# A change to a kernel

A Trainium2 kernel in raw Bass for eight cores. Each change is traced through the code before it is run; then its result is given, and at the end why.

## The inputs

From the reference program:

~~~python
kernel_name = 'mk_recurrent_d1_jaxref_1024_f14e6c'
~~~

The reference program's inputs, by name, type and shape, before any split over the cores:

~~~text
L0_attn_x: float32 [4, 4096, 1024]
L0_attn_Wq: float32 [1024, 1024]
L0_attn_bq: float32 [1024]
L0_attn_Wk: float32 [1024, 1024]
L0_attn_bk: float32 [1024]
L0_attn_Wv: float32 [1024, 1024]
L0_attn_bv: float32 [1024]
L0_attn_Wo: float32 [1024, 1024]
L0_attn_norm_w: float32 [64]
L0_ffn_gate_w: float32 [8, 1024]
L0_ffn_gate_b: float32 [8]
L0_ffn_expert_w: float32 [8, 1024, 1024]
L0_ffn_expert_b: float32 [8, 1024]
~~~

## The kernel

This version passes the check below. Parts that the changes do not touch are left out, as marked.

~~~python
import numpy as np
import ml_dtypes
import concourse.bass as bass
import concourse.mybir as mybir
from concourse.bass_utils import run_bass_kernel_spmd
from contextlib import ExitStack
F32 = mybir.dt.float32
BF16 = mybir.dt.bfloat16
U32 = mybir.dt.uint32
AF = mybir.ActivationFunctionType
ALU = mybir.AluOpType
AX = mybir.AxisListType
# ... lines 13 to 19 left out
ROWS_IN = 12
# ... lines 21 to 33 left out
def build_program(cfg):
    nc = bass.Bass("TRN2", target_bir_lowering=False)
    S, D, KI, C2, RC = cfg["S"], cfg["D"], cfg["KI"], cfg["C2"], cfg["RC"]
    SO, RCO, NE, NQG = cfg["SO"], cfg["RCO"], cfg["NE"], cfg["NQG"]
    NG = S // 512
    NGO = SO // 512
    NTILE = (2 * SO + 127 * NE) // 128
    dt = nc.dram_tensor
    x_d = dt("x", [S, D], F32, kind="ExternalInput")
# ... lines 43 to 61 left out
    s0_d = dt("slots0", [NTILE * 128, 2], U32, kind="ExternalInput")
# ... lines 63 to 66 left out
    slot_d = dt("slots", [NTILE * 128, 2], U32)
    y_d = dt("yslots", [NTILE * 128, D], F32)
    out_d = dt("out", [SO, D], F32, kind="ExternalOutput")
# ... lines 70 to 91 left out
    for n in range(NQ):
        qg = units[n][0]
        for kn in range(8 * (qg + 1)):
            j, par = kn // 2, kn % 2
            p = j - 4 * qg
            shapes.append((n, kn, j // 4 * 2048 + par * 512 + j % 4 * 128,
                           max(0, 128 * p), p >= 0 and par == 0))
    NST = len(shapes)
    NB = NST // 2
# ... lines 101 to 104 left out
    start_of = {first[n] // 2: n for n in range(NQ)}
    z_of = {(end[n] - 1 + LAG) // 2: n for n in range(NQ)}
    load_of = [n // 2 if n < 2 * C2 else n - C2 for n in range(NQ)]
    NL = 3 * C2
    kv_groups = [2 + ld // C2 for ld in range(NL)]
    kv_base = [0, 0, 4096, 8192, 12288, 0, 4096, 8192, *[0, 8192] * 8]
    def kv_after(ld):
        before = [m for m in range(1, ld)
                  if kv_base[m] < kv_base[ld] + 2048 * kv_groups[ld] and
                  kv_base[ld] < kv_base[m] + 2048 * kv_groups[m]]
        return max(n for n in range(NQ) if load_of[n] == max(before))
    chunks = [("T", 0, 0)]
    for k in range(NTILE):
        chunks.append(("H", k, 0))
        if k + 1 < NTILE:
            chunks.append(("T", k + 1, 0))
        chunks.append(("H", k, 1))
    NLAST = len(chunks)
    chunks += [("B", rc, half) for rc in range(ROWS_IN) for half in range(2)]
    NBIAS = len(chunks)
    for rc in range(ROWS_IN):
        chunks += [("O", rc, 0), ("O", rc, 1)]
        if rc >= 4 and rc + 8 < RCO:
            chunks += [("B", rc + 8, 0), ("B", rc + 8, 1)]
    NCH = len(chunks)
    biases = [ch[1:] for ch in chunks if ch[0] == "B"]
    chunk_no = {ch: c for c, ch in enumerate(chunks)}
    pieces = []
    for c in range(NCH):
        if chunks[c][0] == "B":
            pieces.append((c, 0, 1, True))
        elif chunks[c][0] == "T":
            pieces.append((c, 0, KI, True))
        else:
            pieces += [(c, 0, 3, False), (c, 3, 6, False), (c, 6, KI, True)]
    NP = len(pieces)
    stage = [(p[0] >= NLAST) + (p[0] >= NBIAS) for p in pieces]
    windows = [(CH_FROM, CH_TO), (B_FROM, B_TO), (O_FROM, O_TO)]
    def plan():
        pe = act = dve = pool = 0.0
        ready, freed, av_end, z_end = {}, {}, {}, {}
        who, z_who, chunk_who = [], {}, {}
        slot, held, ch_bank, xsT_at = [], [None] * 7, {}, {}
        def free_at(j):
            return freed.get(held[j], 0.0)
        def pairs_left(taken, now):
# ... lines 151 to 162 left out
        at = [([], []) for _ in range(NB + LAG // 2)]
        done = 0
        credit, left, todo = [0.0] * 3, [], []
        for s, (lo, hi) in enumerate(windows):
            left.append(2 * (hi - lo))
            todo.append(sum(t == s for t in stage))
        def fill(b, half, until):
# ... lines 170 to 175 left out
            while done < NP and stage[done] == s and (
                    credit[s] >= 1 or (pe + 0.1 < until and credit[s] > -2)):
                c, lo, hi, ends = pieces[done]
                kind, k, part = chunks[c]
# ... lines 180 to 191 left out
                at[b][half].append(done)
# ... lines 193 to 195 left out
                if ends:
                    by_a = max(act, pe + 0.3) + (1.02 if kind == "T" else 0.69)
                    by_v = max(dve, pe + 0.3) + (0.69 if kind == "T" else 0.75)
                    chunk_who[c] = "A" if by_a < by_v and kind != "O" else "V"
# ... lines 200 to 207 left out
                    if kind == "O" and part == 0:
                        act += 1.02
        for b in range(NB + LAG // 2):
            if b < NB:
                for i in (2 * b, 2 * b + 1):
# ... lines 213 to 216 left out
                    slot.append((j, held[j], held[k]))
# ... lines 218 to 220 left out
                    go = max(pe + 0.33, av_end.get(i - NPAT, 0.0))
# ... lines 222 to 227 left out
                    if mask and i < 2 * CH_FROM and masked < by_v + 0.4:
                        who.append("P")
                        act, pool = by_a, masked
                        freed["S", i], ready[i] = by_a + 0.1, masked + 0.1
                    elif mask or by_v < by_a:
                        who.append("V")
                        dve = by_v
                        freed["S", i], ready[i] = copied + 0.1, by_v + 0.1
                    else:
                        who.append("A")
                        act = by_a
                        freed["S", i] = ready[i] = by_a + 0.1
            if 2 * b >= LAG:
                i = 2 * b - LAG
                n, kn = shapes[i][:2]
                need = max(ready[i], z_end.get(n - 1, 0.0) if kn == 0 else 0.0)
# ... lines 244 to 252 left out
                    if by_a < by_v:
                        act, z_who[z_of[b]] = by_a, "A"
                    else:
                        dve, z_who[z_of[b]] = by_v, "V"
                fill(b, 1, sorted(free_at(j) for j in range(7))[1])
        assert done == NP
        return (who, slot, z_who, chunk_who, at, held, ch_bank,
                [free_at(j) for j in range(7)])
    (who_of, slot, z_who, ch_who, piece_at, last_held, ch_bank,
     last_free) = plan()
    steps = [shapes[i] + (who_of[i],) for i in range(NST)]
    chunk_at = [tuple([pieces[j][0] for j in half if pieces[j][3]]
                      for half in piece_at[b]) for b in range(len(piece_at))]
    group_of = {c: b for b in range(len(chunk_at))
                for half in chunk_at[b] for c in half}
    assert len(group_of) == NCH
    z_at = {n: b for b, n in z_of.items()}
    first_y = group_of[NLAST - 1] + 1
    NZ = (NQG - 1) * C2
    assert first_y < z_at[NZ] and group_of[NLAST] >= first_y
    silu_at = {}
    for rc in range(ROWS_IN):
        silu_at.setdefault(group_of[chunk_no[("O", rc, 0)]], []).append(rc + 2)
    for rc in range(2):
# ... lines 277 to 295 stand in the diff
    n_masked = np.cumsum([s[5] == "P" for s in steps])
    n_own_sq = np.cumsum([s[5] == "V" for s in steps])
    ended = [c for at in chunk_at for half in at for c in half]
    ch_no = {c: 1 + sum(ch_who[d] == ch_who[c] for d in ended[:i])
             for i, c in enumerate(ended)}
    es = ExitStack()
    sem = lambda name: es.enter_context(nc.semaphore(name))
    with es:
        def sbt(name, cols, dtp):
            return es.enter_context(
                nc.sbuf_tensor("s_" + name, [128, cols], dtp))
        we = [sbt(f"we{j}", NE * 512, BF16) for j in range(2 * KI)]
        sb2 = sbt("sb2", 33824, BF16)
        ident = sbt("ident", 128, BF16)
        ones4 = sbt("ones4", 132, BF16)
        masks = sbt("masks", 128, BF16)
        rtab = sbt("rtab", 128, F32)
        tokid = sbt("tokid", 4 * RCO, U32)
        st_rs = sbt("st_rs", RC, F32)
        st_nb = sbt("st_nb", RC, F32)
# ... lines 316 to 327 left out
        sidx = sbt("sidx", 2 * NTILE, U32)
        tex = sbt("tex", NTILE, U32)
# ... lines 330 to 354 left out
        XE = f32(sb2, 25088, NTILE * NE)
# ... lines 356 to 361 left out
        TX = f32(sb2, 26576, NTILE)
# ... lines 363 to 371 left out
        y1 = [f32(we[i // 2], 2048 * (i % 2), 1024) for i in range(12)] * 2
# ... lines 373 to 376 left out
        yo = [f32(we[12 + i // 2], 2048 * (i % 2), 1024) for i in range(4)]
        xc = [f32(we[14 + i // 2], 2048 * (i % 2), 1024) for i in range(4)]
        xnr = [f32(sb2, 27680 + 2048 * i, 1024) for i in range(2)]
# ... lines 380 to 414 left out
        s_vout = [sem(f"v_stored{i}") for i in range(3)]
        s_lg, s_le, s_rt, s_ge, s_rm = (
            sem(n) for n in ("logits", "logits_out", "routed", "gate_exp",
                             "prefix"))
        s_zf, s_sca, s_sid = sem("slots_set"), sem("slots"), sem("ld_slots")
        s_z0, s_az = sem("zeros"), sem("sums_zeroed")
        s_gT, s_gt = sem("gate_turned"), sem("gate_T")
        s_kv = [sem(f"ld_kv{i}") for i in range(C2)]
        s_qT = [sem(f"ld_q{i}") for i in range(4)]
        s_sc, s_act, s_cpy, s_own, s_av = (
            sem(n) for n in ("scores", "act_sq", "dve_cp", "dve_sq", "av"))
        s_zc, s_pm = sem("z_copied"), sem("masked")
        s_zout = [sem(f"z_stored{i}") for i in range(2)]
        s_xg = [sem(f"ld_xs{i}") for i in range(2)]
        s_mt, s_mh = sem("xs_turned"), sem("half_tile")
        s_mb, s_mo = sem("bias_tile"), sem("o_half")
        s_g1 = [sem(f"ld_first{i}") for i in range(12)]
        s_g2 = [sem(f"ld_second{i}") for i in range(12)]
        s_ca, s_cv = sem("chunk_out_act"), sem("chunk_out_dve")
# ... lines 434 to 442 stand in the diff
        s_out = [sem(f"out{i}") for i in range(4)]
        def gate_of(k):
            return sidx[:, :].bitcast(F32)[:, 2 * k + 1:2 * k + 2]
        def both_heads(t, off):
            return t.rearrange("p (u q) -> p u q", u=2)[:, :, off:512]
        def last_tile(g):
            return max(n for n in range(NT) if tiles[n][0] == g)
        def load_x(E, rc):
            if rc >= 8:
                E.wait_ge(s_xn, rc - 7)
            E.dma_start(out=xbuf[rc % 8],
                        in_=x_d[rc * 128:(rc + 1) * 128, :]
                        ).then_inc(s_x[rc % 8], 16)
        def load_rope(E, g):
            if g >= 2:
                E.wait_ge(s_rot, 4 * int(n_kq[last_tile(g - 2)]))
            E.dma_start(
                out=rope[g % 2].rearrange("p (j r) -> p j r", j=4),
                in_=rope_d[:, :, g * 512:(g + 1) * 512].rearrange(
# ... lines 462 to 501 left out
        def store_rows(E, k):
            for half in range(2):
                wait_chunk(E, chunk_no["H", k, half])
            E.dma_start(out=y_d[k * 128:(k + 1) * 128, :], in_=yst[k % 2]
                        ).then_inc(s_yo[k % 2], 16)
        def z_place(E, n):
            qg, w = units[n]
            if n < NZ:
                if n >= 2:
                    E.wait_ge(s_zout[n % 2], 16 * (n // 2))
                return zst[n % 2]
            E.wait_ge(s_mh, 2 * NTILE)
            return zall[w][:, qg * 512:(qg + 1) * 512]
        def wait_pat_free(E, i):
            if i >= NPAT:
                E.wait_ge(s_av, i - NPAT + 1)
            elif i == NPAT - 1:
                E.wait_ge(s_vm, 2 * RC)
        def wait_row_free(E, k):
            if k >= 2:
                E.wait_ge(s_yo[k % 2], 16 * (k // 2))
            elif k == 0:
                E.wait_ge(s_vout[2], 16 * (RC // 2 // 3))
            else:
# ... lines 526 to 532 stand in the diff
            return y1[rc][:, half * 512:(half + 1) * 512]
        def wait_chunk(E, c):
            if ch_who[c] == "A":
                E.wait_ge(s_ca, ch_no[c])
            else:
                E.wait_ge(s_cv, ch_no[c])
        def wait_bank(E, before):
            if before is None:
                return
            kind, i = before
            if kind == "C":
                wait_chunk(E, i)
            elif steps[i][5] != "V":
                E.wait_ge(s_act, int(n_act[i]))
            else:
                E.wait_ge(s_cpy, int(n_cpy[i]))
        def load_z(E, w):
            for i in range(2):
                E.wait_ge(s_zout[i], 16 * (NZ // 2))
            E.dma_start(out=zall[w][:, 0:NZ // C2 * 512],
                        in_=zsp_d[w, :, 0:NZ // C2 * 512]
# ... lines 554 to 560 stand in the diff
        def sync_program(E):
            load_x(E, 0)
            E.dma_start(out=ident[:, :], in_=id_d[:, :]).then_inc(s_id, 16)
            for rc in range(1, 4):
                load_x(E, rc)
            E.dma_start(out=ones4[:, :], in_=o4_d[:, :]).then_inc(s_const, 16)
            E.dma_start(out=bqT[:, :], in_=bqT_d[:, :]).then_inc(s_const, 16)
            E.dma_start(out=bkT[:, :], in_=bkT_d[:, :]).then_inc(s_const, 16)
            E.dma_start(out=nw4[:, :], in_=nw_d[:, :]).then_inc(s_const, 16)
            load_rope(E, 0)
            E.dma_start(out=bv_bc, in_=bv_d[:, :]).then_inc(s_bv, 16)
            E.dma_start(out=gb_bc[:, :], in_=gb_d[:, :]).then_inc(s_bv, 16)
            for rc in range(4, 8):
                load_x(E, rc)
            load_rope(E, 1)
            E.dma_start(out=masks[:, :], in_=mk_d[:, :]).then_inc(s_mk, 16)
            E.dma_start(
                out=rmat[:, :].rearrange("p (c q) -> p c q", c=2),
                in_=rm_d.rearrange("c p q -> p c q")
            ).then_inc(s_rc, 16)
# ... lines 581 to 587 left out
            for n in range(NT):
# ... lines 589 to 591 left out
                if kind != "V":
# ... lines 593 to 597 left out
                    to = (kv_d[g % NGO, 2 * q:2 * q + 2, :, g // NGO, :]
                          if kind == "K" else
                          qsp_d[2 * q:2 * q + 2, :, g * 512:(g + 1) * 512])
                    E.dma_start(
                        out=to.rearrange("c (i e) r -> (c i) e r", e=2),
# ... lines 603 to 621 left out
                        E.wait_ge(s_tr, RC)
                        load_kv(E, 1)
                        E.wait_ge(s_var, NKQ)
                        E.wait_ge(s_kst[0], 16 * (NKQ // 4))
                        load_kv(E, 2)
                    if g + 1 < NGO:
                        store_xn(E, 4 * g + 4 + q)
                    if q == 3 and g + 2 < NG:
                        load_rope(E, g + 2)
                    if g == NG - 2 and q == 3:
                        E.wait_ge(s_sca, 16 * 2 * RCO)
                        E.dma_start(
                            out=sidx[:, :].rearrange("p (k o) -> p k o", o=2),
                            in_=slot_d.rearrange("(k p) o -> p k o", p=128)
                        ).then_inc(s_sid, 16)
            for i in range(1, 4):
                E.wait_ge(s_kst[i], 16 * (NKQ // 4))
            E.wait_ge(s_vout[1], 16 * (RC // 2 // 3))
            load_kv(E, 3)
# ... lines 641 to 646 stand in the diff
                if b - 1 in start_of and start_of[b - 1] >= 1:
                    n = start_of[b - 1]
                    if n + 3 < NQ:
                        load_q(E, n + 3)
                for ld in range(C2 // 2 + 1, NL):
                    if z_at[kv_after(ld)] + 1 == b:
                        load_kv(E, ld)
# ... lines 654 to 665 stand in the diff
                    E.dma_start(
                        out=out_d[rc * 128:(rc + 1) * 128,
                                  half * 512:(half + 1) * 512],
                        in_=yo[rc % 4][:, half * 512:(half + 1) * 512]
                    ).then_inc(s_lout[half], 16)
            for i in range(4):
                E.wait_ge(s_out[i], 16 * (ROWS_IN // 4))
            for half in range(2):
                E.wait_ge(s_lout[half], 16 * (RCO - ROWS_IN))
        def pe_transposes(E, rc):
            E.wait_ge(s_xn, rc + 1)
            if rc >= 1:
                E.wait_ge(s_xnT, rc)
            for ki in range(KI):
                mm = E.transpose(pbt[:, ki * 128:(ki + 1) * 128],
                                 xnbf[rc % 4][:, ki * 128:(ki + 1) * 128],
                                 ident[:, :])
            mm.then_inc(s_tr, 1)
        def pe_slot_free(E, n):
# ... lines 685 to 827 left out
        def pe_bias(E, c):
            rc, half = chunks[c][1:]
# ... lines 830 to 833 left out
        def o_matmul(E, to, rc, half, hp):
            return E.matmul(to, zall[hp][:, rc * 128:(rc + 1) * 128],
                            woT[hp][:, half * 512:half * 512 + 512],
                            start=(hp == 0), stop=(hp == C2 - 1))
        def pe_out(E, c, lo, hi):
            rc, half = chunks[c][1:]
# ... lines 840 to 848 left out
        def pe_turn(E, c):
            k = chunks[c][1]
            E.wait_ge(s_xg[k % 2], 16 * (k // 2 + 1))
            wait_bank(E, ch_bank[c][1])
            to = bank(ch_bank[c][0]).bitcast(BF16)
            for ki in range(KI):
                mm = E.transpose(to[:, ki * 128:(ki + 1) * 128],
# ... lines 856 to 858 left out
        def pe_half(E, c, lo, hi, te):
            kind, k, half = chunks[c]
            at = [E.to_reg(te * 2 + WE_BASE + 8192 * (half * KI + ki))
                  for ki in range(lo, hi)]
            if lo == 0:
                wait_bank(E, ch_bank[c][1])
                wait_chunk(E, chunk_no["T", k, 0])
# ... lines 866 to 871 left out
            if hi == KI:
                mm.then_inc(s_mh, 1)
        def tensor_program(E):
# ... lines 875 to 914 left out
            def pe_pieces(todo):
                for j in todo:
                    c, lo, hi, ends = pieces[j]
                    kind, k, half = chunks[c]
                    if kind == "B":
                        pe_bias(E, c)
                    elif kind == "O":
# ... lines 922 to 932 left out
            for b in range(len(chunk_at)):
                if b < NB:
# ... lines 935 to 942 left out
            for i in range(3):
                for half in range(2):
                    wait_bank(E, last_held[tail_bank(i, half)])
                    for hp in range(C2 - 1):
                        o_matmul(E, bank(tail_bank(i, half)),
                                 ROWS_IN + i, half, hp)
            E.wait_ge(s_zc, NQ)
            for i in range(3):
                for half in range(2):
                    o_matmul(E, bank(tail_bank(i, half)),
                             ROWS_IN + i, half, C2 - 1).then_inc(s_o, 1)
# ... lines 954 to 959 left out
        def act_rstd(E, g):
# ... lines 961 to 965 left out
            E.activation(lnv[:, :], V[:, :, 1], AF.Ln, bias=cst[:, 0:1]
                         ).then_inc(s_lnl, 1)
            E.wait_ge(s_lnl, g + 1)
            E.activation(st_rs[:, 4 * g:4 * g + 4], lnv[:, :], AF.Exp,
                         scale=cst[:, 3:4]).then_inc(s_rs, 1)
        def act_norm(E, rc):
# ... lines 972 to 977 left out
            E.activation(xnbf[rc % 4], xbuf[rc % 8], AF.Identity,
                         scale=st_rs[:, rc:rc + 1], bias=st_nb[:, rc:rc + 1]
# ... lines 980 to 991 left out
        def act_rope(E, g):
            E.wait_ge(s_rope[g % 2], 16 * (g // 2 + 1))
            for j in range(4):
                R = rope[g % 2][:, 512 * j:512 * j + 512]
                E.activation(R, R, AF.Copy, scale=nw4[:, j:j + 1]
                             ).then_inc(s_nw, 1)
        def act_square(E, n):
# ... lines 999 to 1003 left out
            for eo in range(2):
                E.wait_ge(s_pj, 2 * n + eo + 1)
                E.activation(sqb[m % 3][:, eo * 512:(eo + 1) * 512],
                             ptri[n % 3][:, eo * 512:(eo + 1) * 512],
                             AF.Square, bias=b[:, 2 * q + eo:2 * q + eo + 1]
                             ).then_inc(s_sq, 1)
        def act_rq(E, n):
# ... lines 1011 to 1014 left out
            E.activation(lnq[k % 2], p6[:, :], AF.Ln,
                         bias=cst[:, 1:2], scale=cst[:, 2:3]
# ... lines 1017 to 1020 left out
            E.activation(rq[k % 2], lnq[k % 2], AF.Exp,
                         scale=cst[:, 3:4]).then_inc(s_rq, 1)
# ... lines 1023 to 1029 left out
                E.wait_ge(s_sc, i + 1)
                wait_pat_free(E, i)
                E.activation(both_heads(pat[i % NPAT], off),
                             pair(i, off), AF.Square
                             ).then_inc(s_act, 1)
        def act_chunk(E, c):
            kind, k, half = chunks[c]
            p = bank(ch_bank[c][0])
            if kind == "T":
                E.wait_ge(s_mt, k + 1)
                E.copy(xsT[k % 2], p.bitcast(BF16)).then_inc(s_ca, 1)
            elif kind == "B":
                E.wait_ge(s_mb, biases.index((k, half)) + 1)
                wait_sum_free(E, k)
                E.copy(y1_half(k, half), p).then_inc(s_ca, 1)
            else:
                E.wait_ge(s_mh, 2 * k + half + 1)
                wait_row_free(E, k)
                E.activation(yst[k % 2][:, half * 512:(half + 1) * 512], p,
                             AF.Copy, scale=gate_of(k)).then_inc(s_ca, 1)
# ... lines 1050 to 1055 stand in the diff
        def scalar_program(E):
            E.wait_ge(s_set, 5)
            act_rstd(E, 0)
            for r in range(4):
                act_norm(E, r)
            for r in range(4):
                act_xnT(E, r)
            E.wait_ge(s_const, 16 * 4)
            act_rope(E, 0)
            for n in range(NT):
                g, kind, q = tiles[n]
                if kind != "V":
                    act_square(E, n)
                if n >= 1 and tiles[n - 1][1] == "Q":
                    act_rq(E, n - 1)
                if g + 1 < NG:
                    if kind == "K" and q == (3 if g == 0 else 0):
                        act_rstd(E, g + 1)
                    if kind == "K" and q == 3 and g == 0:
                        for r in range(4):
# ... lines 1076 to 1086 left out
                    E.dma_start(out=xn_d[SO:SO + 128, :],
                                in_=sb2[:, 27680:28704]).then_inc(s_az, 16)
                if tiles[n] == (NGO, "V", 0):
                    E.wait_ge(s_rt, RT_DD)
                    E.activation(EX, DD, AF.Exp).then_inc(s_ge, 1)
                if tiles[n] == (NG - 1, "K", 2):
                    act_gates(E, 0)
                if tiles[n] == (NG - 1, "V", 1):
                    act_gates(E, 1)
            for b in range(len(chunk_at)):
                if b < NB:
                    act_step(E, 2 * b)
                    act_step(E, 2 * b + 1)
                for c in chunk_at[b][0]:
                    if ch_who[c] == "A":
                        act_chunk(E, c)
                if b in z_of and z_who[z_of[b]] == "A":
                    act_z(E, z_of[b])
                for c in chunk_at[b][1]:
# ... lines 1106 to 1112 stand in the diff
            E.wait_ge(s_x[rc % 8], 16 * (rc // 8 + 1))
            if rc >= 2:
                E.wait_ge(s_mv, rc - 1)
            for h in range(2):
                E.bn_stats(B[:, 6 * h:6 * h + 6],
                           xbuf[rc % 8][:, 512 * h:512 * h + 512]
                           ).then_inc(s_bst, 1)
            E.wait_ge(s_bst, 2 * rc + 2)
            if g >= 2:
                E.wait_ge(s_nb, g - 1)
            E.bn_aggr(mv[:, 8 * (g % 2) + 2 * r:8 * (g % 2) + 2 * r + 2],
                      B.rearrange("p (h s) -> p h s", h=2)
                      ).then_inc(s_mv, 1)
        def dve_nb(E, g):
            V = mv[:, 8 * (g % 2):8 * (g % 2) + 8].rearrange(
                "p (r t) -> p r t", t=2)
            E.wait_ge(s_rs, g + 1)
            E.scalar_tensor_tensor(st_nb[:, 4 * g:4 * g + 4], V[:, :, 0],
                                   -1.0, st_rs[:, 4 * g:4 * g + 4],
                                   ALU.mult, ALU.mult).then_inc(s_nb, 1)
        def dve_rot(E, n):
# ... lines 1134 to 1143 left out
            for j in range(4):
# ... lines 1145 to 1147 left out
                E.scalar_tensor_tensor(
# ... lines 1149 to 1152 left out
                    ALU.add, ALU.mult).then_inc(s_rot, 1)
        def dve_rk2(E, g):
            n = [i for i in range(NT) if tiles[i] == (g, "K", 3)][0]
            E.wait_ge(s_var, int(n_kq[n]))
            E.tensor_scalar(vk[:, :], p6[:, 0:64], 1.0 / 64, EPS_RMS,
                            ALU.mult, ALU.add).then_inc(s_vk, 1)
# ... lines 1159 to 1167 left out
            E.tensor_single_scalar(rk2[g % 2][:, 0:16], rk2[g % 2][:, 0:16],
                                   rtab[:, 127:128], ALU.mult
                                   ).then_inc(s_rk, 1)
        def dve_q(E, n):
# ... lines 1172 to 1175 left out
            for eo in range(2):
                E.wait_ge(s_add, 2 * m + eo + 1)
                E.tensor_tensor(kst[m % 4][:, eo * 512:(eo + 1) * 512],
                                tb[m % 2][:, 512 * eo:512 * eo + 512],
                                rq[k % 2], ALU.mult).then_inc(s_qm, 1)
        def dve_v(E, n):
# ... lines 1182 to 1187 left out
            for half in range(2):
                E.wait_ge(s_pj, 2 * n + half + 1)
                E.tensor_tensor(vtmp[rc % 2][:, half * 512:(half + 1) * 512],
                                ptri[n % 3][:, half * 512:(half + 1) * 512],
                                bv_bc[:, half * 512:(half + 1) * 512],
                                ALU.add).then_inc(s_vb, 1)
        def dve_logits(E, g):
            E.wait_ge(s_lg, g + 1)
            E.tensor_tensor(
# ... lines 1197 to 1199 left out
                gb_bc[:, :].rearrange("p e -> p () e").broadcast_to(
                    [128, 4, NE]), ALU.add).then_inc(s_le, 1)
# ... lines 1202 to 1210 left out
        kidx = rtab[:, 88:88 + NTILE]
        def dve_route_first(E):
# ... lines 1213 to 1219 left out
            E.tensor_tensor(by_e(W), by_e(O1), over_r(rev, RCO), ALU.mult
# ... lines 1221 to 1226 left out
        def dve_route_second(E):
            E.wait_ge(s_rt, 5)
            E.scalar_tensor_tensor(W, O1, -1e30, L, ALU.mult, ALU.add
# ... lines 1230 to 1236 left out
            E.tensor_tensor(by_e(W), by_e(O2), over_r(rev, RCO), ALU.mult
                            ).then_inc(s_rt, 1)
        def dve_route_both(E):
# ... lines 1240 to 1246 left out
            E.tensor_tensor(MK, O1, O2, ALU.add).then_inc(s_rt, 1)
        def dve_route_gates(E):
            E.wait_ge(s_ge, 1)
            E.tensor_single_scalar(DN, EX, 1.0, ALU.add).then_inc(s_rt, 1)
# ... lines 1251 to 1253 left out
            E.tensor_tensor(g12[:, RCO:2 * RCO], EX, g12[:, 0:RCO], ALU.mult
                            ).then_inc(s_rt, 1)
            E.tensor_tensor(by_e(W), by_e(O1), over_e(g12[:, 0:RCO], RCO),
                            ALU.mult).then_inc(s_rt, 1)
            E.wait_ge(s_rt, 17)
            E.tensor_tensor(by_e(POS), by_e(O2),
                            over_e(g12[:, RCO:2 * RCO], RCO),
                            ALU.mult).then_inc(s_rt, 1)
            E.wait_ge(s_rt, 18)
            E.tensor_tensor(gd[:, :], W, POS, ALU.add).then_inc(s_rt, 1)
# ... lines 1264 to 1276 left out
        def dve_route_places(E):
            E.wait_ge(s_rt, 23)
            E.tensor_tensor(by_e(TB), over_r(TL, NE), by_e(tri), ALU.mult
# ... lines 1280 to 1283 left out
            E.tensor_tensor(TEND, TS, TL, ALU.add).then_inc(s_rt, 1)
            E.scalar_tensor_tensor(by_e(POS), over_r(TS, RCO), 128.0,
                                   by_e(PRE), ALU.mult, ALU.add
                                   ).then_inc(s_rt, 1)
            E.wait_ge(s_rt, 27)
            E.tensor_tensor(W, O1, POS, ALU.mult).then_inc(s_rt, 1)
# ... lines 1290 to 1292 left out
            E.tensor_tensor(W, O2, POS, ALU.mult).then_inc(s_rt, 1)
# ... lines 1294 to 1301 left out
        def dve_route_tiles(E):
            E.wait_ge(s_rt, 34)
            E.tensor_tensor(by_e(XE), over_e(kidx, NTILE),
                            over_r(TEND, NTILE), ALU.is_ge
# ... lines 1306 to 1309 left out
            E.tensor_scalar(tex[:, :], TX, NE - 1.0, 512.0,
                            ALU.min, ALU.mult).then_inc(s_rt, 1)
        def dve_step(E, i):
# ... lines 1313 to 1316 left out
            S = pair(i, off)
            E.wait_ge(s_sc, i + 1)
            wait_pat_free(E, i)
            if mask:
                E.wait_ge(s_mk, 16)
                E.tensor_tensor(
                    P[:, :, 0:128], S[:, :, 0:128],
                    masks[:, :].rearrange("p q -> p () q").broadcast_to(
                        [128, 2, 128]), ALU.mult).then_inc(s_cpy, 1)
                if off < 384:
                    E.tensor_copy(P[:, :, 128:512 - off],
                                  S[:, :, 128:512 - off]).then_inc(s_cpy, 1)
            else:
                E.tensor_copy(P, S).then_inc(s_cpy, 1)
            E.wait_ge(s_cpy, int(n_cpy[i]))
            E.tensor_tensor(P, P, P, ALU.mult).then_inc(s_own, 1)
        def dve_z(E, n):
            E.wait_ge(s_av, end[n])
            E.tensor_copy(z_place(E, n), pz[:, :]).then_inc(s_zc, 1)
        def dve_chunk(E, c):
            kind, k, half = chunks[c]
            p = bank(ch_bank[c][0])
            if kind == "T":
                E.wait_ge(s_mt, k + 1)
                E.tensor_copy(xsT[k % 2], p.bitcast(BF16)).then_inc(s_cv, 1)
            elif kind == "B":
                E.wait_ge(s_mb, biases.index((k, half)) + 1)
                wait_sum_free(E, k)
# ... lines 1345 to 1379 stand in the diff
            E.wait_ge(s_o, i + 1)
            E.wait_ge(s_sil, rc + 1)
            E.wait_ge(s_out[rc % 4], 16 * (ROWS_IN // 4))
            E.tensor_tensor(
                to, bank(tail_bank(rc - ROWS_IN, half)),
                y1[rc][:, half * 512:(half + 1) * 512], ALU.mult
# ... lines 1386 to 1392 stand in the diff
            E.memset(cst[:, 0:1], EPS_LN).then_inc(s_set, 1)
            E.memset(cst[:, 1:2], EPS_RMS).then_inc(s_set, 1)
            E.memset(cst[:, 2:3], 1.0 / 64).then_inc(s_set, 1)
            E.memset(cst[:, 3:4], -0.5).then_inc(s_set, 1)
            E.memset(mkp[:, 0:RCO * NE - NE], 0.0).then_inc(s_set, 1)
            for r in range(4):
                dve_stats(E, r)
            dve_nb(E, 0)
            E.memset(zero, 0.0).then_inc(s_z0, 1)
            for n in range(NT):
                g, kind, q = tiles[n]
                if kind == "V":
                    dve_v(E, n)
                else:
                    dve_rot(E, n)
                if n >= 1 and tiles[n - 1][1] == "Q":
                    dve_q(E, n - 1)
                if n >= 1 and tiles[n - 1][1:] == ("K", 3):
                    dve_rk2(E, g)
# ... lines 1412 to 1424 left out
                if tiles[n] == (NGO, "K", 3):
                    dve_route_both(E)
                if tiles[n] == (NGO, "V", 2):
                    dve_route_gates(E)
                if tiles[n] == (NGO, "V", 3):
                    dve_route_counts(E)
                if tiles[n] == (NGO + 1, "K", 0):
                    dve_route_places(E)
                if tiles[n] == (NGO + 1, "K", 1):
                    dve_route_tiles(E)
            for b in range(len(chunk_at)):
                if b < NB:
                    dve_step(E, 2 * b)
                    dve_step(E, 2 * b + 1)
                for c in chunk_at[b][0]:
                    if ch_who[c] == "V":
                        dve_chunk(E, c)
                if b in z_of and z_who[z_of[b]] == "V":
                    dve_z(E, z_of[b])
# ... lines 1444 to 1453 stand in the diff
        def cast_block(E, j):
            E.dma_start(out=we[j][:, :].rearrange("p (s c) -> p s c", s=4),
                        in_=we_d[j].rearrange("s p c -> p s c")
                        ).then_inc(s_we, 16)
        def pool_mask(E, i):
            off, mask, who = steps[i][3:6]
            if who == "P":
                E.wait_ge(s_mk, 16)
                E.wait_ge(s_act, int(n_act[i]))
                P = both_heads(pat[i % NPAT], off)[:, :, 0:128]
                E.tensor_tensor(
                    P, P, masks[:, :].rearrange("p q -> p () q").broadcast_to(
                        [128, 2, 128]), ALU.mult).then_inc(s_pm, 1)
        def gather_rows(E, k):
            if k >= 2:
                E.wait_ge(s_mt, k - 1)
            E.indirect_dma_start(
                out=xs[k % 2], out_offset=None, in_=xn_d[:, :],
                in_offset=bass.IndirectOffsetOnAxis(
                    ap=sidx[:, 2 * k:2 * k + 1], axis=0)
            ).then_inc(s_xg[k % 2], 16)
        def gather_sum(E, rc, second):
            s, i = ((s_g1, rc), (s_g2, RCO + rc))[second]
            if second:
                E.wait_ge(s_g1[rc % 12], 16 * (rc // 12 + 1))
            else:
                for half in range(2):
                    wait_chunk(E, chunk_no["B", rc, half])
            E.indirect_dma_start(
                out=y1[rc], out_offset=None, in_=y_d[:, :],
                in_offset=bass.IndirectOffsetOnAxis(
                    ap=idx[:, i:i + 1], axis=0),
                compute_op=ALU.add).then_inc(s[rc % 12], 16)
        def pool_rest(E, rc):
            t, x = xnr[rc % 2], xc[rc % 4]
# ... lines 1489 to 1496 stand in the diff
                    out=wk[q // 2][:, q % 2 * 2048:q % 2 * 2048 + 2048].rearrange(
                        "p (c o) -> p c o", c=2),
                    in_=wk_d[2 * q:2 * q + 2].rearrange("c p o -> p c o")
                ).then_inc(s_wk[q], 16)
            for q in range(4):
                E.dma_start(
                    out=wq[q // 2][:, q % 2 * 2048:q % 2 * 2048 + 2048].rearrange(
                        "p (c o) -> p c o", c=2),
                    in_=wq_d[2 * q:2 * q + 2].rearrange("c p o -> p c o")
                ).then_inc(s_wq[q], 16)
            for half in range(2):
                E.dma_start(
                    out=wv[half][:, :].rearrange("p (s c) -> p s c", s=4),
                    in_=wv_d[half].rearrange("s p c -> p s c")
                ).then_inc(s_wv[half], 16)
            E.dma_start(out=gw_sb[:, :].rearrange("p (k e) -> p k e", k=KI),
                        in_=gw_d.rearrange("k p e -> p k e")
                        ).then_inc(s_small, 16)
            E.dma_start(out=eb_sb[0:NE, :], in_=eb_d[:, :]
                        ).then_inc(s_small, 16)
            sent = 0
            for n in range(NT):
                g, kind, q = tiles[n]
                if kind == "V":
# ... lines 1521 to 1525 left out
                    for half in range(2):
                        E.wait_ge(s_vb, 2 * rc + half + 1)
                        E.tensor_tensor(
# ... lines 1529 to 1537 left out
                            ALU.mult).then_inc(s_vm, 1)
                else:
                    m = int(n_kq[n]) - 1
                    T = [tb[m % 2][:, 512 * j:512 * j + 512]
# ... lines 1542 to 1544 left out
                    for eo in range(2):
                        E.wait_ge(s_rot, 4 * m + 3 + eo)
                        to = (kst[m % 4][:, eo * 512:(eo + 1) * 512]
                              if kind == "K" else T[eo])
                        E.tensor_tensor(to, T[eo], T[2 + eo],
                                        ALU.add).then_inc(s_add, 1)
# ... lines 1551 to 1580 left out
            for b in range(len(chunk_at)):
                if b < NB:
# ... lines 1583 to 1589 left out
                for c in sum(chunk_at[b - 1], []) if b >= 1 else []:
                    if chunks[c][0] == "T" and chunks[c][1] + 2 < NTILE:
                        gather_rows(E, chunks[c][1] + 2)
                if b == first_y:
                    E.wait_ge(s_mh, 2 * NTILE)
                    for i in range(2):
                        E.dma_start(
                            out=we[6 + i][:, :].rearrange(
                                "p (c o) -> p c o", c=4),
                            in_=wo_d[4 * i:4 * i + 4].rearrange(
                                "c p o -> p c o")).then_inc(s_wo, 16)
                    for w in range(C2):
                        load_z(E, w)
                    for i in range(2):
                        E.wait_ge(s_yo[i], 16 * ((NTILE + 1 - i) // 2))
                    for rc in range(4):
                        load_xc(E, rc)
                    for rc in range(ROWS_IN + 6):
                        if rc < ROWS_IN:
# ... lines 1609 to 1623 stand in the diff
        with nc.Block() as block:
            block.tensor(tensor_program)
            block.vector(vector_program)
            block.scalar(scalar_program)
            block.gpsimd(gpsimd_program)
            block.sync(sync_program)
    return nc
def _perm_blocks(cfg, parity):
    RC = cfg["RC"]
    own = list(range(parity, RC, 2))
    return own + [(b - 1) % RC for b in own]
def _rope_tables(cfg, perm):
    S, DH = cfg["S"], 64
    inv = 1.0 / (10000.0 ** (np.arange(0, DH, 2, dtype=np.float64) / DH))
    t = np.arange(S, dtype=np.float64)
    fr = np.outer(t, inv)
    emb = np.concatenate([fr, fr], axis=1)
    rowperm = np.concatenate([np.arange(b * 128, (b + 1) * 128) for b in perm])
    cos = (np.cos(emb) / 8.0).astype(np.float32)[rowperm].T
# ... lines 1643 to 1646 left out
def _consts(cfg, parity):
# ... lines 1648 to 1655 left out
    NE = cfg["NE"]
# ... lines 1657 to 1671 left out
def _core_inputs(cfg, core, ins):
    S, D, KI, C2 = cfg["S"], cfg["D"], cfg["KI"], cfg["C2"]
    NE = cfg["NE"]
# ... lines 1675 to 1725 left out
def _assemble(cfg, outs):
    S, D = cfg["S"], cfg["D"]
    B = cfg["NCORES"] // 2
    full = np.empty((B, S, D), np.float32)
    for b_idx in range(B):
# ... lines 1731 to 1743 left out
~~~

## The check

Each version is built for the chip and then run in the instruction-level simulator with its race detector on. The run must end, and the outputs must be finite and agree with the reference within bounds. A version can fail by a data race, a semaphore race, a deadlock, NaN or inf, wrong values, a read of memory that it has not written, or a refusal by the build. The simulator fills memory that was never written with NaN and refuses most reads of bytes that still belong to an earlier tile. The race detector takes semaphore waits and drains, with what follows from them, as order. Queue order serves between TensorE's matmuls and transposes, except in the row-tile case below; on another engine it does not order a compute instruction's write after an earlier compute instruction's read, whatever the distance. It also counts as data races, when nothing orders them, two engines on one PSUM bank and 32-partition quadrant, reads included; two matmuls from different row tiles of one tiling mode into one bank and quadrant; and two Pool instructions in which different Q7 cores both read or both write the same 16 partitions, the cores being counted from each operand's start partition. A wait on an engine's compute instruction covers its earlier compute instructions. Most reads of SBUF or PSUM bytes last written under another tensor's name are refused, padding included.

## Change 1, to the kernel above

~~~diff
--- before.py
+++ after.py
@@ -277,19 +277,10 @@
         silu_at.setdefault(group_of[NBIAS] - 1, []).insert(rc, rc)
     silu_at.setdefault(group_of[NCH - 1] + 1, []).extend(
         range(ROWS_IN + 2, RCO))
-    xn_at, final_at = {}, {}
-    for rc in range(2):
-        xn_at.setdefault(group_of[NBIAS] - 2, []).append(rc)
-    for rc in range(ROWS_IN):
-        b = group_of[chunk_no[("O", rc, 1)]]
-        xn_at.setdefault(min(b + 1, NB + 2), []).append(rc + 2)
-        final_at.setdefault(min(b + 2, NB + 2), []).append(rc)
-    for rc in range(ROWS_IN + 2, RCO):
-        xn_at.setdefault(NB + 2, []).append(rc)
-    out_at = {}
-    for rc in range(ROWS_IN):
-        out_at.setdefault(min(group_of[chunk_no[("O", rc, 1)]] + 4,
-                              len(chunk_at) - 1), []).append(rc)
+    freed_at = {}
+    for rc in range(RCO - 4):
+        freed_at.setdefault(min(group_of[chunk_no[("O", rc, 1)]] + 1,
+                                len(chunk_at) - 1), []).append(rc)
     n_act = np.cumsum([s[5] != "V" for s in steps])
     n_cpy = np.cumsum([0 if s[5] != "V" else 1 + (s[4] and s[3] < 384)
                        for s in steps])
@@ -434,9 +425,9 @@
         s_yo = [sem(f"y_stored{i}") for i in range(2)]
         s_xc = [sem(f"ld_xc{i}") for i in range(8)]
         s_zr = sem("ld_z")
-        s_sil, s_xr, s_rs1, s_rs2 = (
-            sem(n) for n in ("silu", "xn_row", "xn_gated", "rest"))
-        s_fin = sem("final")
+        s_sil, s_xr, s_rs1, s_rs2, s_pr, s_pre = (
+            sem(n) for n in ("silu", "xn_row", "xn_gated", "rest", "gated",
+                             "x_copied"))
         s_o, s_te = sem("o_mm"), sem("last_gated")
         s_last = [sem(f"last_final{i}") for i in range(2)]
         s_lout = [sem(f"last_out{i}") for i in range(2)]
@@ -526,7 +517,7 @@
                 E.wait_ge(s_vm, 2 * RC)
         def wait_sum_free(E, rc):
             if rc >= 12:
-                E.wait_ge(s_fin, rc - 11)
+                E.wait_ge(s_pr, rc - 11)
             else:
                 E.wait_ge(s_mh, 2 * NTILE)
         def y1_half(rc, half):
@@ -554,7 +545,7 @@
                         ).then_inc(s_zr, 16)
         def load_xc(E, rc):
             if rc >= 4:
-                E.wait_ge(s_fin, rc - 3)
+                wait_chunk(E, chunk_no["O", rc - 4, 1])
             E.dma_start(out=xc[rc % 4], in_=x_d[rc * 128:(rc + 1) * 128, :]
                         ).then_inc(s_xc[rc] if rc < 4 else s_xc[4 + rc % 4],
                                    16)
@@ -641,6 +632,7 @@
             wait_projections(E)
             E.wait_ge(s_vm, 2 * RC)
             load_kv(E, 4)
+            copy_at = {100 + 8 * rc: rc for rc in range(ROWS_IN)}
             for b in range(len(chunk_at)):
                 if b - 1 in z_of and z_of[b - 1] < NZ:
                     store_z(E, z_of[b - 1])
@@ -654,12 +646,13 @@
                 for c in sum(chunk_at[b - 1], []) if b >= 1 else []:
                     if chunks[c][0] == "H" and chunks[c][2] == 1:
                         store_rows(E, chunks[c][1])
-                for rc in out_at.get(b, []):
-                    E.wait_ge(s_fin, rc + 1)
+                for rc in freed_at.get(b, []):
+                    load_xc(E, rc + 4)
+                if b in copy_at:
+                    rc = copy_at[b]
                     E.dma_start(out=out_d[rc * 128:(rc + 1) * 128, :],
-                                in_=yo[rc % 4]).then_inc(s_out[rc % 4], 16)
-                    if rc + 4 < RCO:
-                        load_xc(E, rc + 4)
+                                in_=x_d[rc * 128:(rc + 1) * 128, :]
+                                ).then_inc(s_pre, 16)
             for rc in range(ROWS_IN, RCO):
                 for half in range(2):
                     E.wait_ge(s_last[half], rc - ROWS_IN + 1)
@@ -1050,6 +1043,19 @@
         def act_z(E, n):
             E.wait_ge(s_av, end[n])
             E.copy(z_place(E, n), pz[:, :]).then_inc(s_zc, 1)
+        def act_xn_row(E, rc):
+            if rc < 4:
+                E.wait_ge(s_xc[rc], 16)
+            else:
+                E.wait_ge(s_xc[4 + rc % 4], 16 * (rc // 4))
+            to = xc[rc % 4]
+            if rc >= ROWS_IN:
+                to = xnr[rc % 2]
+                if rc >= ROWS_IN + 2:
+                    E.wait_ge(s_rs2, rc - ROWS_IN - 1)
+            E.activation(to, xc[rc % 4], AF.Identity,
+                         scale=st_rs[:, rc:rc + 1], bias=st_nb[:, rc:rc + 1]
+                         ).then_inc(s_xr, 1)
         def act_silu(E, rc):
             E.wait_ge(s_g2[rc % 12], 16 * (rc // 12 + 1))
             E.activation(y1[rc], y1[rc], AF.Silu).then_inc(s_sil, 1)
@@ -1106,7 +1112,11 @@
                     if ch_who[c] == "A":
                         act_chunk(E, c)
                 for rc in silu_at.get(b, []):
+                    if rc < ROWS_IN:
+                        act_xn_row(E, rc)
                     act_silu(E, rc)
+            for rc in range(ROWS_IN, RCO):
+                act_xn_row(E, rc)
         def dve_stats(E, rc):
             g, r = divmod(rc, 4)
             B = bst[:, 12 * (rc % 2):12 * (rc % 2) + 12]
@@ -1345,35 +1355,18 @@
                 E.tensor_copy(y1_half(k, half), p).then_inc(s_cv, 1)
             elif kind == "O":
                 E.wait_ge(s_mo, 2 * k + half + 1)
-                E.wait_ge(s_sil, k + 1)
+                E.wait_ge(s_xr, k + 1)
                 if k >= 4 and half == 0:
                     E.wait_ge(s_out[k % 4], 16 * (k // 4))
                 E.tensor_tensor(yo[k % 4][:, half * 512:(half + 1) * 512], p,
-                                y1[k][:, half * 512:(half + 1) * 512],
-                                ALU.mult).then_inc(s_cv, 1)
+                                xc[k % 4][:, half * 512:(half + 1) * 512],
+                                ALU.add).then_inc(s_cv, 1)
             else:
                 E.wait_ge(s_mh, 2 * k + half + 1)
                 wait_row_free(E, k)
                 E.tensor_single_scalar(
                     yst[k % 2][:, half * 512:(half + 1) * 512], p,
                     gate_of(k), ALU.mult).then_inc(s_cv, 1)
-        def dve_xn_row(E, rc):
-            if rc < 4:
-                E.wait_ge(s_xc[rc], 16)
-            else:
-                E.wait_ge(s_xc[4 + rc % 4], 16 * (rc // 4))
-            if rc >= 2:
-                E.wait_ge(s_rs2, rc - 1)
-            else:
-                E.wait_ge(s_mh, 2 * NTILE)
-            E.tensor_scalar(xnr[rc % 2], xc[rc % 4], st_rs[:, rc:rc + 1],
-                            st_nb[:, rc:rc + 1], ALU.mult, ALU.add
-                            ).then_inc(s_xr, 1)
-        def dve_final(E, rc):
-            wait_chunk(E, chunk_no["O", rc, 1])
-            E.wait_ge(s_rs2, rc + 1)
-            E.tensor_tensor(yo[rc % 4], yo[rc % 4], xc[rc % 4], ALU.add
-                            ).then_inc(s_fin, 1)
         def dve_last_rows(E, rc, half):
             i = 2 * (rc - ROWS_IN) + half
             to = yo[rc % 4][:, half * 512:(half + 1) * 512]
@@ -1386,7 +1379,7 @@
             ).then_inc(s_te, 1)
             if half == 1:
                 E.wait_ge(s_te, i + 1)
-                E.wait_ge(s_rs2, rc + 1)
+                E.wait_ge(s_rs2, rc - ROWS_IN + 1)
                 E.tensor_tensor(to, to, xc[rc % 4][:, 512:1024], ALU.add
                                 ).then_inc(s_last[1], 1)
         def vector_program(E):
@@ -1444,10 +1437,6 @@
                 for c in chunk_at[b][1]:
                     if ch_who[c] == "V":
                         dve_chunk(E, c)
-                for rc in xn_at.get(b, []):
-                    dve_xn_row(E, rc)
-                for rc in final_at.get(b, []):
-                    dve_final(E, rc)
             for rc in range(ROWS_IN, RCO):
                 for half in range(2):
                     dve_last_rows(E, rc, half)
@@ -1489,8 +1478,19 @@
             E.wait_ge(s_xr, rc + 1)
             E.wait_ge(s_sil, rc + 1)
             E.tensor_tensor(t, t, y1[rc], ALU.mult).then_inc(s_rs1, 1)
-            E.wait_ge(s_rs1, rc + 1)
+            E.wait_ge(s_rs1, rc - ROWS_IN + 1)
             E.tensor_tensor(x, x, t, ALU.add).then_inc(s_rs2, 1)
+        def pool_row(E, rc):
+            wait_chunk(E, chunk_no["O", rc, 1])
+            E.wait_ge(s_sil, rc + 1)
+            E.tensor_tensor(yo[rc % 4], yo[rc % 4], y1[rc], ALU.mult
+                            ).then_inc(s_pr, 1)
+            E.wait_ge(s_pr, rc + 1)
+            if rc == 0:
+                E.wait_ge(s_pre, 16 * ROWS_IN)
+            E.dma_start(out=out_d[rc * 128:(rc + 1) * 128, :],
+                        in_=yo[rc % 4], accum_op=ALU.add
+                        ).then_inc(s_out[rc % 4], 16)
         def gpsimd_program(E):
             for q in range(4):
                 E.dma_start(
@@ -1609,15 +1609,19 @@
                             gather_sum(E, rc, False)
                         if rc >= 6:
                             gather_sum(E, rc - 6, True)
-            for rc in range(RCO):
-                pool_rest(E, rc)
+            for rc in range(ROWS_IN):
+                pool_row(E, rc)
                 if 8 <= rc < ROWS_IN:
                     gather_sum(E, rc + 4, False)
-                if 10 <= rc < ROWS_IN + 2:
+                if 10 <= rc < ROWS_IN:
                     gather_sum(E, rc + 2, True)
+            for rc in range(ROWS_IN + 2, RCO):
+                gather_sum(E, rc, True)
+            for rc in range(ROWS_IN, RCO):
+                pool_rest(E, rc)
             for rc in range(ROWS_IN, RCO):
                 E.wait_ge(s_te, 2 * (rc - ROWS_IN) + 1)
-                E.wait_ge(s_rs2, rc + 1)
+                E.wait_ge(s_rs2, rc - ROWS_IN + 1)
                 E.tensor_tensor(yo[rc % 4][:, 0:512], yo[rc % 4][:, 0:512],
                                 xc[rc % 4][:, 0:512], ALU.add
                                 ).then_inc(s_last[0], 1)
~~~

### Trace

1. The diff, hunk by hunk.
 - Schedule tables: `xn_at`, `final_at` and `out_at` go. `freed_at` comes, keyed by the group of O(rc,1) plus 1.
 - Semaphores: `s_fin` goes; `s_pr` and `s_pre` come.
 - `wait_sum_free` now waits on `s_pr`. `load_xc` waits on O(rc-4,1).
 - Sync: reloads xc through `freed_at`, and copies x_d to out_d at groups 100+8*rc.
 - ACT: `act_xn_row`, in place on xc for rows 0-11 and into xnr for rows 12 and up.
 - DVE: the O chunk is now p + xc into yo. `dve_xn_row` and `dve_final` go. The `s_rs2` counts are rebased.
 - Pool: `pool_row` multiplies yo by y1 and issues an accumulating DMA to out_d. `pool_rest` runs for rows 12 and up only. The gathers are re-placed.

2. Sizes. `wo_d[4 * i:4 * i + 4]` for i = 0, 1 gives C2 = 8, which matches `kv_base` (24 entries = 3*C2). The bias loop and the four last rows fit RCO = 16, NQG = 4. Then NST = 8*(8+16+24+32) = 640 and NB = 320. Silu rows: O(r,0)'s group gets r+2, so 12 and 13 sit at the groups of O(10,0) and O(11,0). Rows 14 and 15 come one group after the last chunk.

3. Values. Before: p*y + (x + xn*y). Now: (p + xn)*y accumulated onto x in DRAM. Same sum. Rows 12-15 keep the old form. The algebra agrees.

4. Does the accumulate meet written bytes? Sync issues 12 copies at b = 100 to 188, each `then_inc(s_pre, 16)`. Pool waits `16 * ROWS_IN` = 192, the full total, before its first accumulate. No partial count is used, so the Trainium skill's DMA page warning about shared semaphores does not bite. The same page ties accumulate to the GpSimd queue, and this DMA is on `E` = gpsimd. Row ranges are disjoint. Closed.

5. Could `s_pre` deadlock? O chunks need `load_z`, which waits `s_zout` at 16*12 each, so z 23 must be stored. Units 0-23 hold 384 steps, so z 23 falls at group 191 or later, after sync's b = 188. Sync has passed its last copy by then. Closed.

6. xc rotation. Row 4: sync waits O(0,1) and loads xc[0], `s_xc[4]` = 16; `act_xn_row(4)` waits 16*(4//4) = 16. Row 12 waits 48, the third increment of that semaphore. DVE O(4,0) waits `s_xr >= 5`, and ACT issues rows in order. Reload 8 waits O(4,1), and `wait_chunk` covers half 0. Load row r+2 is issued after O(r-2,1), and ACT wants it at O(r,0). Closed.

7. yo rotation. O(4,0) waits `s_out[0] >= 16`, row 0's accumulate complete, and that DMA followed `s_pr >= 1`. The last rows wait `16 * (ROWS_IN // 4)` = 48, reached by rows 0, 4, 8 on index 0. Closed.

8. y1 rotation. B(12) waits `s_pr >= 1`, which is row 0's multiply, the last reader of y1[0]. B(15) waits 4. `pool_row(3)` needs O(3,1) and silu 3, both before B(15). Closed.

9. xnr. The removed wait `s_mh, 2 * NTILE` guarded older use of that part of sb2. ACT row 12 comes after its load, which waits O(8,1). DVE waited `s_mo` there, and the PE increment covers all earlier PE work, H chunks included. Row 14 waits `s_rs2 >= 1`, row 15 waits 2, which matches `pool_rest` 12 and 13. Closed.

10. The moved gathers. Pool order at the end is now, with rc = 9 (`pool_row(9)`, first gather 13) between the first two:
 - rc = 8: `pool_row(8)`, first gather 12.
 - rc = 10: `pool_row(10)`, first gather 14, second gather 12.
 - rc = 11: `pool_row(11)`, first gather 15, second gather 13.
 - then second gathers 14 and 15, then `pool_rest(12)`.
 Who waits for second gather 12? ACT's `act_silu(12)`, with `s_g2[0] >= 32`, in the loop at the group g of O(10,0).

11. What does second gather 12 now wait for? Pool's own queue: `pool_row(10)` opens with `wait_chunk(E, chunk_no["O", rc, 1])`, that is O(10,1) evacuated by DVE. Before the change this position held `pool_rest(10)`, which waited on the xn row (placed after O(8,1)) and silu 10. Neither needed O(10,1).

12. Can PE reach O(10,1) while ACT is stuck at the end of group g? O(10,1) is three pieces after O(10,0). The O stage has 72 O pieces plus 8 bias pieces. It needs z 23, so it starts at group 191 or later. Over at most about 130 groups that is about 0.3 piece a half group. Even over 100 groups it is 0.4. Three pieces then take about 4 groups. The second `fill` condition allows a burst down to credit -2, so a shorter gap is possible. O_FROM and O_TO are left out, so the exact gap cannot be formed.

13. How far does PE run without ACT? In group g+1 PE writes scores 2g+2 and 2g+3, each into a pair of banks out of seven. `wait_bank` waits `s_act` for the previous occupant if its step was not V. `act_step` for group g+1 stands behind `act_silu(12)` in ACT's queue. With at most three pairs, a pair held by an A step of group g+1 is wanted again about group g+2 or g+3. The AV of such a step also needs ACT. PE stops there, before its later pieces.

14. Does DVE take those steps instead? `who_of` is fixed at build. The V branch takes masked steps or those where `by_v < by_a`, and DVE needs a copy plus a multiply. Steps marked "A" must occur often. The escape is O(10,0) lying past NB = 320, where no `act_step` is left. O(10,0)'s end has nine pieces behind it, about 11 groups before the stage ends at the average rate. The old clamp `NB + 2` and the silu list one group past the last chunk suggest the stage ends near NB. So g is near 310, with ACT steps still due.

15. The cycle: ACT silu(12) → second gather 12 → Pool `pool_row(10)` → DVE O(10,1) → PE O(10,1) → PE score or AV of a group after g → ACT `act_step` behind silu(12). Row 13 repeats it with O(11,0), `pool_row(11)` and O(11,1). For rows 2-11 the second gathers are issued before the `pool_row` loop, so no such cycle forms.

16. Tail. Silus 14 and 15 wait on gathers behind `pool_row(11)`. They sit past the last chunk's group, with at most few or no ACT steps after them. `pool_rest(12)` needs `s_xr >= 13`, which ACT gives after all silus, and second gather 15 is already issued. No cycle there.

17. Weighing. Buffers, counts and values hold. The one fault is the order cycle of step 15. It needs O(10,0) and O(10,1) (or the row 11 pair) more than a group or two apart while ACT steps remain, which the piece rate makes likely though the windows are not printed. Forecast: the engines stop, a deadlock.

Verdict before the run: it deadlocks (chance of passing: 27 in 100).

### Result

The version deadlocked.

~~~text
DeadlockException: Deadlock detected!
simulate(): machine quiescent with 5 timeline(s) still parked — deadlock:
  Core 0: DVE waits for PE, PE waits for ACT, ACT waits for PL, PL waits for DVE.
  Core 0: DVE is stuck at I-11852 (EventSemaphore, just before kernel.py:1340): scores (Sem186) is 618 and must be >= 620. PE I-9189 (Matmult, kernel.py:796) would add 1, but comes 2 instructions after I-9187, where PE is stuck; 21 more instructions would add to it.
  Core 0: PE is stuck at I-9187 (EventSemaphore, just before kernel.py:796): act_sq (Sem187) is 433 and must be >= 434. ACT I-14151 (Activation, kernel.py:1025) would add 1, but comes 4 instructions after I-14147, where ACT is stuck; 18 more instructions would add to it.
  Core 0: ACT is stuck at I-14147 (EventSemaphore, just before kernel.py:1061): ld_second0 (Sem213) is 16 and must be >= 32. PL I-15088 (DMACopy, kernel.py:1471) would add 16, but comes 11 instructions after I-15077, where PL is stuck.
  Core 0: PL is stuck at I-15077 (EventSemaphore, just before kernel.py:1486): chunk_out_dve (Sem226) is 100 and must be >= 101. DVE I-11859 (TensorTensor, kernel.py:1361) would add 1, but comes 7 instructions after I-11852, where DVE is stuck; 2 more instructions would add to it.
  Core 0: SP is stuck at I-15714 (EventSemaphore, just before kernel.py:549): chunk_out_dve (Sem226) is 100 and must be >= 101. DVE I-11859 (TensorTensor, kernel.py:1361) would add 1, but comes 7 instructions after I-11852, where DVE is stuck; 2 more instructions would add to it.
~~~

## Trying a fix

Step 15 found it. PL's `chunk_out_dve` 101 is O(10,1) in `pool_row(10)`; ACT's `ld_second0` 32 is second gather 12, behind it; PE's `act_sq` 434 and DVE's `scores` 620 follow. Second gathers 12 and 13 must precede `pool_row(10)` and `pool_row(11)`.

~~~diff
--- before.py
+++ after.py
@@ -1611,9 +1611,9 @@
                             gather_sum(E, rc - 6, True)
             for rc in range(ROWS_IN):
+                if rc >= 10:
+                    gather_sum(E, rc + 2, True)
                 pool_row(E, rc)
-                if 8 <= rc < ROWS_IN:
+                if rc >= 8:
                     gather_sum(E, rc + 4, False)
-                if 10 <= rc < ROWS_IN:
-                    gather_sum(E, rc + 2, True)
             for rc in range(ROWS_IN + 2, RCO):
                 gather_sum(E, rc, True)
~~~

Silu 12 now needs only `pool_row(9)`, hence O(9,1), which precedes O(10,0); silu 13 needs O(10,1), which precedes O(11,0). First gathers 12 and 13 are issued earlier and waited for. No count or buffer moves. The tail gathers 14 and 15 follow the last chunk. The risk left is a race in the end rows that the deadlock hid, such as `xnr` reuse in left-out lines. Chance of passing: 83 in 100.

The patched version passed the check.

The run confirms that issuing the second gathers ahead of `pool_row(10)` and `pool_row(11)` removes the deadlock; the patched version was not run on a chip. It cures the fault and gives up nothing of the change. "must precede" is too strong: moving silus 12 and 13 past O(10,1) and O(11,1) in `silu_at` would also break the circle.

## Why change 1 failed

Each engine's queue runs in order, so a new wait at the head of `pool_row` also holds every gather behind it. What protected these gathers before was that the Pool work ahead of them asked for nothing that came after their silus. The rule comes from the code and the message. The Trainium skill's hang page names unsatisfiable waits as a cause, so a chip running this order would hang too.

The trace in hindsight. Step 15 decided it, built on steps 10, 11 and 13. Its cycle is the one reported, for row 12. Step 2's 640 steps are confirmed: 618 scores plus 22 more.

Step 12 is likely false: "Three pieces then take about 4 groups". ACT stopped at group 307 or earlier, likely 307, and DVE's seventh instruction after the wait fits O(10,1) in group 309, so about 2. Its rate was an average, because O_FROM and O_TO are left out. Step 14's "g is near 310" was a guess of the same kind; 307 is likely.

The result settles the doubt of steps 12 to 14: ACT steps were still due, and the gap was wide enough. The row 13 repeat in step 15 was not reached. The patched version passed with both rows' second gathers moved, so no run shows whether row 13 alone would have stopped. Its pass also agrees with steps 3 to 9 and 16 on values, counts, buffers and the tail.

To carry over. When a producer's DMA is queued behind a new wait, follow that wait through every engine to the DMA's consumer. Check that the consumer's own queue holds, behind the consumer, nothing that the wait needs.
